# A change to a kernel

A Trainium2 kernel in raw Bass. Each change is traced through the code before it is run; then its result is given, and at the end why.

## The inputs

From the reference program:

~~~python
kernel_name = 'mk_gnn_resnorm_d2_gnn_r8_0943e0'
~~~

The reference program's inputs, by name, type and shape:

~~~text
x: float32 [12500, 64]
src: int32 [200000]
dst: int32 [200000]
edge_attr_32: float32 [200000, 32]
L0_gnn_u: float32 [1]
L0_gnn_W1f: float32 [96, 128]
L0_gnn_b1f: float32 [128]
L0_gnn_W2f: float32 [128, 64]
L0_gnn_b2f: float32 [64]
L0_gnn_W1p: float32 [96, 128]
L0_gnn_b1p: float32 [128]
L0_gnn_W2p: float32 [128, 64]
L0_gnn_b2p: float32 [64]
L0_gnn_Wc1: float32 [128, 128]
L0_gnn_bc1: float32 [128]
L0_gnn_Wc2: float32 [128, 64]
L0_gnn_bc2: float32 [64]
L1_gnn_Wl0: float32 [64, 64]
L1_gnn_bl0: float32 [64]
L1_gnn_Wr0: float32 [64, 64]
L1_gnn_Wl1: float32 [64, 64]
L1_gnn_bl1: float32 [64]
L1_gnn_Wr1: float32 [64, 64]
~~~

## The kernel

This version passes the check below. Parts that the changes do not touch are left out, as marked.

~~~python
from contextlib import ExitStack
import concourse.bass as bass
from concourse import mybir
F32 = mybir.dt.float32
I32 = mybir.dt.int32
ALU = mybir.AluOpType
ACT = mybir.ActivationFunctionType
AX_X = mybir.AxisListType.X
P = 128
N = 12500
E = 200000
D = 64
DE = 32
H = 128
TILES = 4
GROUP = TILES * P
GROUPS = -(-E // GROUP)
LAST = E - GROUP
OVERLAP = (GROUPS - 1) * GROUP - LAST
PAIRS = (GROUPS - 1) // 2
W = 64
NW = N + W
CH = 500
CP, CQ = 125, 4
CHUNKS = N // CH
NB = 3
ROWS = 12800
ZCOLS = ROWS * D // P
XFIRST = 6
LOADS = [98, 98, 98, GROUPS - 3 * 98]
# ... lines 31 to 33 left out
def build(nc, x, src, dst, ea, W1f, b1f, W2f, b2f, W1p, b1p, W2p, b2p, Wc1, bc1, Wc2, bc2,
          Wl0, bl0, Wr0, Wl1, bl1, Wr1, out):
    future = [nc.dram_tensor(f"future{q}", [ROWS, D], F32).ap() for q in range(TILES)]
# ... lines 37 to 42 left out
    with ctx:
# ... lines 44 to 66 left out
        bank = [ps(f"bank{i}", [P, 512]) for i in range(8)]
# ... lines 68 to 75 left out
        dump = sb("dump", [P, 1])
        dump_i = sb("dump_i", [P, 1], I32)
        eps = sb("eps", [P, 1])
        w1px = sb("w1px", [D + 1, H])
        w1fx = sb("w1fx", [D, H])
        w1pe = sb("w1pe", [W + DE, H])
        w2f = sb("w2f", [H, D])
        w2p = sb("w2p", [H, D])
        b2frow = sb("b2frow", [P, D])
        b2pcol = sb("b2pcol", [D, 1])
        wc1 = sb("wc1", [2 * D, H])
        bc1col = sb("bc1col", [H, 1])
        wc2 = sb("wc2", [H, D])
        bc2col = sb("bc2col", [D, 1])
        wc2c = sb("wc2c", [H, D])
# ... lines 91 to 95 left out
        src_i = sb("src_i", [P, GROUPS, TILES], I32)
        rel0 = sb("rel0", [P, GROUPS, TILES])
        rel = sb("rel", [P, GROUPS, TILES])
        base0 = sb("base0", [1, GROUPS])
        base = sb("base", [1, GROUPS])
        base_i = sb("base_i", [1, GROUPS], I32)
# ... lines 102 to 110 left out
        WEIGHTS = [
            (w1px[0:D, :], W1p[0:D, :]), (w1px[D:D + 1, :], row(b1p)), (w1fx[:, :], W1f[0:D, :]),
            (w1pe[W:W + DE, :], W1p[D:D + DE, :]), (w2f[:, :], W2f), (w2p[:, :], W2p),
            (b2frow[:, :], row(b2f).to_broadcast([P, D])), (b2pcol[:, :], col1(b2p)),
# ... lines 115 to 129 left out
        spans = tmp("spans", [1, GROUPS])
# ... lines 131 to 139 left out
        wc2T = tmp("wc2T", [D, H])
# ... lines 141 to 147 left out
        with nc.Block() as block:
# ... lines 149 to 170 left out
            def _(pool):
# ... lines 172 to 185 left out
                nc.gpsimd.tensor_copy(dump[:, :], dump_i[:, :]).then_inc(s_const, 1)
                pool.wait_ge(sA_zero, 1)
                for q in range(TILES):
                    half = future[q].rearrange("(h p r) d -> h p (r d)", h=2, p=P)
# ... lines 190 to 196 left out
            def _(act):
# ... lines 198 to 206 left out
                for c in range(CHUNKS):
# ... lines 208 to 210 left out
                    act.copy(natural(chunkT[:, c % NB, :]), slots(bank[c % 2][0:D, 0:CH])).then_inc(sA_T, 1)
            @block.tensor
            def _(pe):
                def turn_x(c):
# ... lines 215 to 217 left out
                    for q in range(CQ):
                        last = pe.transpose(bank[c % 2][0:D, q * CP:(q + 1) * CP],
                                            xin[:, c % NB, q * D:(q + 1) * D], ident[0:CP, 0:CP])
                    last.then_inc(sA_t, 1)
                def turn_indices(k, frm, c):
# ... lines 223 to 226 left out
                    for q in range(TILES):
                        last = pe.transpose(bank[2 + k % 2][:, q * size:(q + 1) * size], v[:, q, :],
                                            ident[0:size, 0:size])
                    last.then_inc(s_turn, 1)
# ... lines 231 to 239 left out
                for c, size in enumerate(LOADS):
                    pe.transpose(bank[4][0:1, g0:g0 + size], low[0:size, c:c + 1], ident[0:size, 0:size])
                    last = pe.transpose(bank[5][0:1, g0:g0 + size], span[0:size, c:c + 1], ident[0:size, 0:size])
                    g0 += size
                last.then_inc(s_rowt, 1)
# ... lines 245 to 250 left out
                pe.transpose(bank[6][0:D, 2 * H:3 * H], wc2[:, :], ident[:, :]).then_inc(s_wt, 1)
                pe.wait_ge(s_wtc, 1)
                pe.wait_ge(s_centre, 1)
                pe.matmul(bank[7][:, 0:D], wc2T[:, :], centre[:, :], start=True, stop=True)
                pe.matmul(bank[7][0:1, D:2 * D], bc2col[:, :], centre[:, :], start=True, stop=True).then_inc(s_wc, 1)
            @block.vector
            def _(dve):
                dve.wait_ge(s_idx[0], 16 * 5)
                for p0, p1, c0, c1 in parts:
                    dve.tensor_copy(dst_f[p0:p1, c0:c1, :], dst_g[p0:p1, c0:c1, :]).then_inc(s_float, 1)
                dve.wait_ge(s_float, 2)
                for p0, p1, c0, c1 in parts:
                    dve.tensor_reduce(low[p0:p1, c0:c1], dst_f[p0:p1, c0:c1, :], AX_X, ALU.min).then_inc(s_ext, 1)
                    dve.tensor_reduce(high[p0:p1, c0:c1], dst_f[p0:p1, c0:c1, :], AX_X, ALU.max).then_inc(s_ext, 1)
                dve.wait_ge(s_ext, 4)
                for c in range(4):
                    dve.tensor_scalar(dst_f[0:LOADS[c], c, :], dst_f[0:LOADS[c], c, :], low[0:LOADS[c], c:c + 1],
                                      None, ALU.subtract).then_inc(s_rel, 1)
                for p0, p1, c0, c1 in parts:
                    dve.tensor_tensor(span[p0:p1, c0:c1], high[p0:p1, c0:c1], low[p0:p1, c0:c1],
                                      ALU.subtract).then_inc(s_rel, 1)
                dve.wait_ge(s_idx[1], 16 * 5)
                for p0, p1, c0, c1 in parts:
                    dve.tensor_copy(src_f[p0:p1, c0:c1, :], src_g[p0:p1, c0:c1, :]).then_inc(s_float, 1)
                dve.wait_ge(s_float, 4)
                dve.wait_ge(s_const, 7)
                dve.tensor_tensor(centre[:, :], ident[0:D, 0:D], mean[:, :], ALU.subtract).then_inc(s_centre, 1)
                dve.wait_ge(s_centre, 1)
                dve.tensor_scalar(xc[0:D, :], centre[:, :], 2.0, None, ALU.mult)
                k = 0
                g0 = 0
                for c, size in enumerate(LOADS):
                    for to in (rel0, src_i):
                        dve.wait_ge(s_turn, k + 1)
                        t = bank[2 + k % 2][:, 0:TILES * size].rearrange("p (q g) -> p q g", q=TILES)
                        dve.tensor_copy(to[:, g0:g0 + size, :].rearrange("p g q -> p q g"), t).then_inc(s_turned, 1)
                        k += 1
                    g0 += size
                dve.wait_ge(s_turned, 8)
                dve.memset(rel0[0:OVERLAP // TILES, GROUPS - 1, :], -1.0e6).then_inc(s_turned, 1)
                dve.wait_ge(s_rowt, 1)
                dve.tensor_copy(base0[:, :], bank[4][0:1, 0:GROUPS]).then_inc(s_turned, 1)
                dve.tensor_copy(spans[:, :], bank[5][0:1, 0:GROUPS]).then_inc(s_row, 1)
                dve.wait_ge(s_row, 1)
                dve.tensor_reduce(widest[:, :], spans[:, :], AX_X, ALU.max).then_inc(s_row, 1)
                dve.wait_ge(s_row, 2)
                dve.tensor_copy(widest_i[:, :], widest[:, :]).then_inc(s_row, 1)
                dve.wait_ge(s_row, 3)
                dve.tensor_single_scalar(more_i[:, :], widest_i[:, :], W.bit_length() - 1, ALU.logical_shift_right).then_inc(s_row, 1)
                dve.wait_ge(s_row, 4)
                dve.tensor_scalar(rounds_i[:, :], more_i[:, :], 1, None, ALU.add).then_inc(s_row, 1)
                dve.wait_ge(s_turned, 10)
                dve.tensor_copy(rel[:, :, :], rel0[:, :, :])
                dve.tensor_copy(base[:, :], base0[:, :])
                dve.wait_ge(s_wt, 1)
                dve.tensor_copy(wc2T[:, :], bank[6][0:D, 2 * H:3 * H]).then_inc(s_wtc, 1)
                turned = bank[6][0:D, 0:4 * D].rearrange("p (l a d) -> p l a d", l=2, a=2)
                dve.tensor_copy(wlT[:, :, :], turned[:, :, 0, :])
                dve.tensor_copy(wrT[0:D, :, :], turned[:, :, 1, :])
                dve.wait_ge(s_wc, 1)
                dve.tensor_copy(wc2c[:, :], bank[7][:, 0:D])
                dve.tensor_copy(xc[D:D + 1, :], bank[7][0:1, D:2 * D])
        next_stage()
        rounds = nc.values_load(rounds_i[0:1, 0:1], min_val=1, max_val=N // W + 1)
        srcm = tmp("srcm", [P, GROUPS, TILES])
        inwin = tmp("inwin", [P, GROUPS, TILES])
        comb = tmp("comb", [P, 2, TILES, W + DE])
        xwin = tmp("xwin", [D, 2, W])
        wwin = tmp("wwin", [W + DE + 1, 2, H])
        gbuf = tmp("gbuf", [P, 2, TILES, D])
        srcT = tmp("srcT", [D + 1, 2, GROUP])
        skey = tmp("skey", [P, 2, TILES])
        equal = tmp("equal", [P, 2, TILES, P])
        later = tmp("later", [P, 2, TILES])
        away = tmp("away", [P, 2, TILES])
        pick = tmp("pick", [P, 2, TILES])
        sidx = tmp("sidx", [P, 2, TILES], I32)
        featT = tmp("featT", [W + DE + 1, 2, GROUP])
        hidf = tmp("hidf", [H, 2, GROUP])
        msg = tmp("msg", [P, 2, TILES, D])
# ... lines 331 to 337 stand in the diff
            return edge_sems[-1]
        s_prep = esem("s_prep")
        s_wedge = esem("s_wedge")
        s_ea = [esem(f"s_ea{b}") for b in range(2)]
        s_win = [esem(f"s_win{b}") for b in range(2)]
        s_gat = [sem(f"s_gat{b}") for b in range(2)]
        s_sc = [sem(f"s_sc{q}") for q in range(TILES)]
        gathered = [16 * TILES * (PAIRS + 1), 16 * TILES * PAIRS]
        added = 16 * GROUPS
        s_open = esem("s_open")
        s_scdone = esem("s_scdone")
        s_pe_open = esem("s_pe_open")
        s_sp_open = esem("s_sp_open")
        s_gidx = esem("s_gidx")
        s_sm = esem("s_sm")
        s_oh = esem("s_oh")
        s_eu = esem("s_eu")
        s_away = esem("s_away")
        s_pick = esem("s_pick")
        s_sidx = esem("s_sidx")
        s_msb = esem("s_msb")
        s_ones = esem("s_ones")
        s_W = esem("s_W")
        s_wwin = esem("s_wwin")
        s_X = esem("s_X")
        s_srcT = esem("s_srcT")
        s_pslope = esem("s_pslope")
        s_acc = esem("s_acc")
        s_stk = esem("s_stk")
        s_slope = esem("s_slope")
        s_hf = esem("s_hf")
        s_hp = esem("s_hp")
        s_sb = esem("s_sb")
        s_R = esem("s_R")
        s_T = esem("s_T")
        s_F = esem("s_F")
        s_P = esem("s_P")
        s_M = esem("s_M")
        s_D = esem("s_D")
        s_S = esem("s_S")
        def over_groups(eng, step, first=0):
            step(0, 0, 0, True)
            step(1, 0, 1, True)
            with eng.Fori(1, PAIRS) as i:
                step(2 * i, i, 0, False)
                step(2 * i + 1, i, 1, False)
            step(GROUPS - 1, PAIRS, 0, False)
        def final(g):
            return isinstance(g, int) and g == GROUPS - 1
        def windows(dve, done):
            dve.tensor_scalar(base_i[:, :], base[:, :], float(N), None, ALU.min).then_inc(done, 1)
        def next_windows(dve):
            dve.tensor_scalar(rel[:, :, :], rel[:, :, :], -float(W), None, ALU.add)
            dve.tensor_scalar(base[:, :], base[:, :], float(W), None, ALU.add)
        ea_main = ea[0:(GROUPS - 1) * GROUP, :].rearrange("(g p q) f -> g p q f", p=P, q=TILES)
        ea_last = ea[LAST:E, :].rearrange("(p q) f -> p q f", q=TILES)
        window_b = window[:, :].unsqueeze(1).to_broadcast([P, TILES, W])
        with nc.Fori(0, rounds) as r:
            with nc.Block() as block:
                @block.sync
                def _(sp):
                    for b in range(2):
                        sp.dma_start(wwin[W:W + DE, b, :], W1f[D:D + DE, :]).then_inc(s_wedge, 16)
                        sp.dma_start(wwin[W + DE:W + DE + 1, b, :], row(b1f)).then_inc(s_wedge, 16)
                    sp.wait_ge(s_prep, 4)
                    def step(g, pair, b, early):
                        if not early:
                            sp.wait_ge(s_T, g - 1)
                        sp.dma_start(comb[:, b, :, W:W + DE], ea_last if final(g) else ea_main[g]).then_inc(s_ea[b], 16)
                        at = sp.value_load(base_i[0:1, g:g + 1] if isinstance(g, int)
                                            else base_i[0:1, bass.DynSlice(g, 1)], min_val=0, max_val=N)
                        if not early:
                            sp.wait_ge(s_W, g - 1)
                        sp.sem_inc(s_sp_open, 1)
                        sp.dma_start(xwin[:, b, :], xT[:, bass.DynSlice(at, W)]).then_inc(s_win[b], 16)
                    over_groups(sp, step)
                @block.gpsimd
                def _(pool):
                    def gathers(b):
                        for q in range(TILES):
# ... lines 418 to 423 stand in the diff
                    gathers(0)
                    def step(g, pair, b, early):
                        if not final(g):
                            if not (isinstance(g, int) and g == 0):
                                pool.wait_ge(s_X, g)
                            pool.wait_ge(s_gidx, g + 2)
# ... lines 430 to 446 stand in the diff
                def _(dve):
                    dve.tensor_copy(gidx[:, 0, :], src_i[:, 0, :]).then_inc(s_gidx, 1)
                    windows(dve, s_prep)
                    dve.tensor_single_scalar(inwin[:, :, :], rel[:, :, :], 0.0, ALU.is_ge).then_inc(s_prep, 1)
                    dve.tensor_scalar(srcm[:, :, :], src_i[:, :, :], dump[:, 0:1], None, ALU.subtract).then_inc(s_prep, 1)
                    dve.wait_ge(s_prep, 3)
                    dve.scalar_tensor_tensor(out=inwin[:, :, :], in0=rel[:, :, :], scalar=float(W), in1=inwin[:, :, :],
                                             op0=ALU.is_lt, op1=ALU.mult).then_inc(s_prep, 1)
                    dve.wait_ge(s_prep, 4)
                    dve.tensor_tensor(srcm[:, :, :], srcm[:, :, :], inwin[:, :, :], ALU.mult).then_inc(s_prep, 1)
                    dve.wait_ge(s_prep, 5)
                    dve.tensor_scalar(srcm[:, :, :], srcm[:, :, :], dump[:, 0:1], None, ALU.add).then_inc(s_prep, 1)
                    dve.wait_ge(s_prep, 6)
                    def col(t, g):
                        return t[:, g, :] if isinstance(g, int) else t[:, bass.DynSlice(g, 1), :].rearrange("p a q -> p (a q)")
                    def add_sums(g):
                        at = dve.value_load(base_i[0:1, g:g + 1] if isinstance(g, int)
                                            else base_i[0:1, bass.DynSlice(g, 1)], min_val=0, max_val=N)
                        if not (isinstance(g, int) and g == 0):
                            dve.wait_ge(s_acc, 2 * g)
                        dve.wait_ge(s_S, g + 1)
                        v = acc[:, bass.DynSlice(at, W)]
# ... lines 469 to 474 stand in the diff
                        if not early:
                            dve.wait_ge(s_R, g - 1)
                        dve.tensor_copy(skey[:, b, :], col(srcm, g)).then_inc(s_sm, 1)
                        if not early:
                            dve.wait_ge(s_S, g - 1)
                        dve.tensor_tensor(comb[:, b, :, 0:W], window_b,
                                          col(rel, g).unsqueeze(2).to_broadcast([P, TILES, W]),
# ... lines 482 to 487 stand in the diff
                        for q in range(TILES):
                            dve.scalar_tensor_tensor(out=equal[:, b, q, :], in0=psR[:, q * P:(q + 1) * P],
                                                     scalar=skey[:, b, q:q + 1], in1=triu[:, :],
                                                     op0=ALU.is_equal, op1=ALU.mult,
# ... lines 492 to 518 stand in the diff
                        act.wait_ge(s_T, g + 1)
                        act.copy(featT[0:W + DE, b, :], psT[0:W + DE, :]).then_inc(s_stk, 1)
                        act.wait_ge(s_W, g + 1)
# ... lines 522 to 527 stand in the diff
                        act.activation(hidf[:, b, :], psF[:, :], ACT.Copy, scale=SLOPE).then_inc(s_slope, 1)
                        if not early:
# ... lines 530 to 540 stand in the diff
                        if not (isinstance(g, int) and g == 0):
                            pe.wait_ge(s_acc, 2 * g)
                        pe.wait_ge(s_hp, g + 1)
                        for q in range(TILES):
                            pe.matmul(psS[:, 0:W], hidp[:, b, q * P:(q + 1) * P], comb[:, b, q, 0:W],
                                      start=(q == 0), stop=(q == TILES - 1))
                        for q in range(TILES):
# ... lines 548 to 553 stand in the diff
                        first = isinstance(g, int) and g == 0
                        if not first:
                            pe.wait_ge(s_eu, 4 * g)
                        pe.wait_ge(s_sm, g + 1)
                        for q in range(TILES):
                            last = pe.transpose(psR[:, q * P:(q + 1) * P],
                                                skey[:, b, q:q + 1].to_broadcast([P, P]), ident[:, :])
                        last.then_inc(s_R, 1)
                        pe.wait_ge(s_ea[b], 16 * pair + 16)
                        if not first:
                            pe.wait_ge(s_stk, g)
                        pe.wait_ge(s_oh, g + 1)
                        for q in range(TILES):
# ... lines 567 to 576 stand in the diff
                        if not first:
                            pe.wait_ge(s_srcT, g)
                        pe.sem_inc(s_pe_open, 1)
# ... lines 580 to 585 stand in the diff
                        pe.wait_ge(s_stk, g + 1)
                        pe.matmul(psF[:, :], wwin[:, b, :], featT[:, b, :], start=True, stop=True).then_inc(s_F, 1)
                        if not first:
                            pe.wait_ge(s_hp, g)
                        pe.wait_ge(s_srcT, g + 1)
                        for q in range(TILES):
                            tile = slice(q * P, (q + 1) * P)
# ... lines 593 to 615 stand in the diff
            for t in range(CHUNKS + len(works) - 1):
                for s in reversed(range(len(works))):
                    if works[s] and 0 <= t - s < CHUNKS:
                        works[s](t - s)
        def buffers(where, *shapes):
            return [tmp(f"{where}_{name}", [rows, NB, n]) for name, rows, n in shapes]
        x1_c = x1.rearrange("(c p q) d -> c p (q d)", p=CP, q=CQ)
        h1_c = h1.rearrange("(c p q) d -> c p (q d)", p=CP, q=CQ)
        out_c = out.rearrange("(c p q) d -> c p (q d)", p=CP, q=CQ)
        future_c = [f[0:N, :].rearrange("(c p q) d -> c p (q d)", p=CP, q=CQ) for f in future]
        def chunk(t, c):
            return t[:, c * CH:(c + 1) * CH]
        def stored(sems, c, each=1):
            return sems[c % NB], 16 * each * (c // NB)
        def all_stored(eng, sems, each=1):
            for b in range(NB):
                eng.wait_ge(sems[b], 16 * each * len(range(b, CHUNKS, NB)))
        def by_slot(t):
            return t.rearrange("p (q d) -> p q d", q=CQ)
        def per_node(t):
            return t.unsqueeze(2).to_broadcast([CP, CQ, D])
        fut = tmp("fut", [CP, NB, TILES, CQ * D])
        fsum, past, flow, hidc, xT_b, yc, sq, var, x1T_b, rows = buffers(
            "c", ("fsum", CP, CQ * D), ("past", D, CH), ("flow", 2 * D, CH), ("hidc", H, CH), ("xTb", D + 1, CH),
            ("yc", CP, CQ * D), ("sq", CP, CQ * D), ("var", CP, CQ), ("x1Tb", D, CH), ("rows", CP, CQ * D))
        (c_ones, c_s1, c_s2, c_sum, c_P, c_C, c_past, c_max, c_inv, c_I, c_flow, c_F, c_fT, c_H, c_hb, c_hc, c_O, c_yc,
         c_sq, c_var, c_sd, c_rs, c_rows, c_T, c_x1T) = [tsem(f"c_{i}") for i in range(25)]
        c_fut = [tsem(f"c_fut{b}") for b in range(NB)]
        c_xT = [tsem(f"c_xT{b}") for b in range(NB)]
        c_stT = [tsem(f"c_stT{b}") for b in range(NB)]
        c_st = [tsem(f"c_st{b}") for b in range(NB)]
        psP, psFu, psH, psO, psTr, psC, psI = bank[0:7]
        with nc.Block() as block:
            @block.sync
            def _(sp):
                def load_futures(c):
                    if c >= NB:
                        sp.wait_ge(c_sum, c - NB + 1)
                    for k in range(TILES):
                        sp.dma_start(fut[:, c % NB, k, :], future_c[k][c]).then_inc(c_fut[c % NB], 16)
                def load_x(c):
                    if c >= NB:
                        sp.wait_ge(c_O, c - NB + 1)
                    sp.dma_start(xT_b[0:D, c % NB, :], xT[:, c * CH:(c + 1) * CH]).then_inc(c_xT[c % NB], 16)
                def store_rows(c):
                    sp.wait_ge(c_rows, c + 1)
                    sp.dma_start(x1_c[c], rows[:, c % NB, :]).then_inc(c_st[c % NB], 16)
                def store_T(c):
                    sp.wait_ge(c_x1T, c + 1)
                    sp.dma_start(x1T[c], x1T_b[:, c % NB, :]).then_inc(c_stT[c % NB], 16)
                stages(load_futures, None, load_x, None, None, None, None, store_rows, store_T)
                all_stored(sp, c_st)
                all_stored(sp, c_stT)
            @block.gpsimd
            def _(pool):
                def sum_tables(c):
                    b = c % NB
                    pool.wait_ge(c_fut[b], 16 * TILES * (c // NB + 1))
                    if c >= NB:
                        pool.wait_ge(c_F, c - NB + 1)
                    pool.tensor_tensor(fsum[:, b, :], fut[:, b, 0, :], fut[:, b, 1, :], ALU.add).then_inc(c_s1, 1)
                    pool.wait_ge(c_s1, c + 1)
                    pool.tensor_tensor(fsum[:, b, :], fsum[:, b, :], fut[:, b, 2, :], ALU.add).then_inc(c_s2, 1)
                    pool.wait_ge(c_s2, c + 1)
                    pool.tensor_tensor(fsum[:, b, :], fsum[:, b, :], fut[:, b, 3, :], ALU.add).then_inc(c_sum, 1)
                def clear_sums(c):
                    pool.wait_ge(c_P, c + 1)
                    pool.memset(chunk(acc[0:D, :], c), 0.0)
                pool.memset(acc[0:D, N:NW], 0.0)
                pool.tensor_copy(rel[:, :, :], rel0[:, :, :])
                pool.tensor_copy(base[:, :], base0[:, :])
                stages(None, sum_tables, None, clear_sums)
            @block.vector
            def _(dve):
                dve.memset(xT_b[D:D + 1, :, :], 1.0).then_inc(c_ones, 1)
                def past_side(c):
                    b = c % NB
                    if c >= NB:
                        dve.wait_ge(c_flow, c - NB + 1)
                    dve.wait_ge(c_P, c + 1)
                    dve.scalar_tensor_tensor(out=past[:, b, :], in0=chunk(cnt, c), scalar=b2pcol[:, 0:1],
                                             in1=psP[0:D, 0:CH], op0=ALU.mult, op1=ALU.add).then_inc(c_past, 1)
# ... lines 698 to 701 left out
                def past_mean(c):
# ... lines 703 to 707 left out
                    dve.tensor_tensor(natural(flow[0:D, b, :]), natural(past[:, b, :]), slots(psI[0:D, 0:CH]),
                                      ALU.mult).then_inc(c_flow, 1)
                def leaky(c):
                    b = c % NB
                    dve.wait_ge(c_hb, c + 1)
                    dve.scalar_tensor_tensor(out=hidc[:, b, :], in0=hidc[:, b, :], scalar=SLOPE, in1=hidc[:, b, :],
                                             op0=ALU.mult, op1=ALU.max).then_inc(c_hc, 1)
                def variance(c):
# ... lines 716 to 719 left out
                    dve.tensor_reduce(var[:, b, :], by_slot(sq[:, b, :]), AX_X, ALU.add).then_inc(c_var, 1)
                def normal(c):
# ... lines 722 to 728 left out
                    dve.tensor_tensor(by_slot(rows[:, b, :]), by_slot(yc[:, b, :]), per_node(var[:, b, :]),
                                      ALU.mult).then_inc(c_rows, 1)
                stages(None, past_side, past_mean, leaky, None, variance, normal)
            @block.scalar
            def _(act):
                def future_side(c):
# ... lines 735 to 737 left out
                    act.copy(natural(flow[D:2 * D, c % NB, :]), slots(psFu[0:D, 0:CH])).then_inc(c_fT, 1)
# ... lines 739 to 743 left out
                def centred(c):
# ... lines 745 to 750 left out
                    act.copy(yc[:, b, :], psO[0:CP, 0:CQ * D]).then_inc(c_yc, 1)
# ... lines 752 to 755 left out
                def turned(c):
# ... lines 757 to 759 left out
                    act.copy(natural(x1T_b[:, c % NB, :]), slots(psTr[0:D, 0:CH])).then_inc(c_x1T, 1)
                stages(None, None, future_side, hidden, centred, deviation, None, turned)
            @block.tensor
            def _(pe):
                pe.wait_ge(c_ones, 1)
                def past_side(c):
# ... lines 766 to 771 left out
                    for q in range(CQ):
                        last = pe.transpose(psC[0:CP, q:q + 1], v[:, q, :], ident[0:1, 0:1])
                    last.then_inc(c_C, 1)
                def spread_inverse(c):
# ... lines 776 to 778 left out
                    for q in range(CQ):
                        last = pe.transpose(psI[0:D, q * CP:(q + 1) * CP], inv[:, c, q:q + 1].to_broadcast([CP, D]),
                                            ident[0:CP, 0:CP])
                    last.then_inc(c_I, 1)
# ... lines 783 to 785 left out
                    for q in range(CQ):
                        last = pe.transpose(psFu[0:D, q * CP:(q + 1) * CP], fsum[:, c % NB, q * D:(q + 1) * D],
                                            ident[0:CP, 0:CP])
                    last.then_inc(c_F, 1)
# ... lines 790 to 795 left out
                def centred(c):
# ... lines 797 to 801 left out
                    for q in range(CQ):
                        o = psO[0:CP, q * D:(q + 1) * D]
                        pe.matmul(o, natural(hidc[:, b, :])[:, q, :], wc2c[:, :], start=True, stop=False)
                        last = pe.matmul(o, natural(xT_b[:, b, :])[:, q, :], xc[:, :], start=False, stop=True)
                    last.then_inc(c_O, 1)
                def turn_back(c):
# ... lines 808 to 810 left out
                    for q in range(CQ):
                        last = pe.transpose(psTr[0:D, q * CP:(q + 1) * CP], rows[:, c % NB, q * D:(q + 1) * D],
                                            ident[0:CP, 0:CP])
                    last.then_inc(c_T, 1)
                stages(None, past_side, spread_inverse, hidden, centred, None, None, turn_back)
        next_stage()
        for layer in range(2):
# ... lines 818 to 830 left out
            t_S = lsem("S")
            t_acc = lsem("acc")
            with nc.Fori(0, rounds) as r:
                with nc.Block() as block:
                    @block.gpsimd
                    def _(pool):
                        def step(g, pair, b, early):
                            pool.wait_ge(t_gidx, g + 1)
                            if not early:
                                pool.wait_ge(t_S, g - 1)
                            pool.sem_inc(t_open, 1)
                            for q in range(TILES):
                                pool.indirect_dma_start(
                                    out=gb1[:, b, q, :], out_offset=None, in_=frm[:, :],
                                    in_offset=bass.IndirectOffsetOnAxis(ap=gidx[:, b, q:q + 1], axis=0)).then_inc(t_gat[b], 16)
                        over_groups(pool, step)
                    @block.vector
                    def _(dve):
                        windows(dve, t_prep)
                        dve.wait_ge(t_prep, 1)
                        def col(t, g):
                            return t[:, g, :] if isinstance(g, int) else t[:, bass.DynSlice(g, 1), :].rearrange("p a q -> p (a q)")
                        def add_sums(g, b):
                            at = dve.value_load(base_i[0:1, g:g + 1] if isinstance(g, int)
                                                else base_i[0:1, bass.DynSlice(g, 1)], min_val=0, max_val=N)
                            if not (isinstance(g, int) and g == 0):
                                dve.wait_ge(t_acc, g)
                            dve.wait_ge(t_S, g + 1)
                            v = acc[0:D, bass.DynSlice(at, W)]
                            dve.tensor_tensor(v, v, bank[b][0:D, 0:W], ALU.add).then_inc(t_acc, 1)
                        def step(g, pair, b, early):
                            if not early:
                                dve.wait_ge(t_S, g - 1)
                            dve.tensor_copy(gidx[:, b, :], col(src_i, g)).then_inc(t_gidx, 1)
                            dve.tensor_tensor(oneh[:, b, :, :], window_b,
                                              col(rel, g).unsqueeze(2).to_broadcast([P, TILES, W]),
                                              ALU.is_equal).then_inc(t_oh, 1)
                            if not (isinstance(g, int) and g == 0):
                                add_sums(g - 1, 1 - b)
                        over_groups(dve, step)
                        add_sums(GROUPS - 1, 0)
                        next_windows(dve)
                    @block.tensor
                    def _(pe):
                        def step(g, pair, b, early):
                            if not early:
# ... lines 877 to 879 left out
                            pe.sem_inc(t_open, 1)
                            for q in range(TILES):
                                last = pe.matmul(bank[b][0:D, 0:W], gb1[:, b, q, :], oneh[:, b, q, :],
                                                 start=(q == 0), stop=(q == TILES - 1))
                            last.then_inc(t_S, 1)
# ... lines 885 to 890 left out
            if layer == 1:
                res, y, yc, ysq, tot, var, last_b = buffers(
                    L, ("res", CP, CQ * D), ("y", CP, CQ * D), ("yc", CP, CQ * D), ("ysq", CP, CQ * D), ("tot", CP, CQ),
                    ("var", CP, CQ), ("last", CP, CQ * D))
# ... lines 895 to 901 left out
            with nc.Block() as block:
# ... lines 903 to 937 left out
                if layer == 1:
                    @block.gpsimd
                    def _(pool):
                        def residual(c):
# ... lines 942 to 946 left out
                            pool.tensor_tensor(y[:, b, :], rows[:, b, :], res[:, b, :], ALU.add).then_inc(u_y, 1)
# ... lines 948 to 957 left out
                def _(dve):
                    dve.memset(own[D:D + 1, :, :], 1.0).then_inc(u_ones, 1)
                    def combine(c):
                        b = c % NB
                        dve.wait_ge(u_A, c + 1)
                        dve.tensor_tensor(by_slot(t_b[:, b, :]), by_slot(psA[0:CP, 0:CQ * D]), per_node(inv[:, c, :]),
                                          ALU.mult).then_inc(u_t, 1)
# ... lines 965 to 968 left out
                        dve.tensor_tensor(h_b[:, b, :], t_b[:, b, :], psB[0:CP, 0:CQ * D], ALU.add).then_inc(u_h, 1)
                    def length(c):
                        b = c % NB
                        dve.wait_ge(u_hsq, c + 1)
                        dve.tensor_reduce(norm[:, b, :], by_slot(hsq[:, b, :]), AX_X, ALU.add).then_inc(u_n2, 1)
                    def unit(c):
# ... lines 975 to 985 left out
                        dve.scalar_tensor_tensor(out=by_slot(rows[:, b, :]), in0=by_slot(h_b[:, b, :]), scalar=0.0,
                                                 in1=per_node(norm[:, b, :]), op0=ALU.max, op1=ALU.mult).then_inc(u_rows, 1)
                    def mean_y(c):
# ... lines 989 to 992 left out
                        dve.tensor_reduce(tot[:, b, :], by_slot(y[:, b, :]), AX_X, ALU.add).then_inc(u_tot, 1)
                        dve.wait_ge(u_tot, c + 1)
                        dve.tensor_scalar(tot[:, b, :], tot[:, b, :], 1.0 / D, None, ALU.mult).then_inc(u_mean, 1)
                    def variance(c):
                        b = c % NB
                        dve.wait_ge(u_ysq, c + 1)
                        dve.tensor_reduce(var[:, b, :], by_slot(ysq[:, b, :]), AX_X, ALU.add).then_inc(u_var, 1)
                    def normal(c):
# ... lines 1001 to 1007 left out
                        dve.tensor_tensor(by_slot(last_b[:, b, :]), by_slot(yc[:, b, :]), per_node(var[:, b, :]),
                                          ALU.mult).then_inc(u_last, 1)
# ... lines 1010 to 1014 left out
                def _(act):
# ... lines 1016 to 1025 left out
                    def turned(c):
# ... lines 1027 to 1029 left out
                        act.copy(natural(hT_b[:, c % NB, :]), slots(psTr[0:D, 0:CH])).then_inc(u_hT, 1)
# ... lines 1031 to 1045 left out
                def _(pe):
                    pe.wait_ge(u_ones, 1)
                    def products(c):
# ... lines 1049 to 1052 left out
                        for q in range(CQ):
                            last = pe.matmul(psA[0:CP, q * D:(q + 1) * D], v[:, q, :], wlT[:, layer, :],
                                             start=True, stop=True)
                        last.then_inc(u_A, 1)
# ... lines 1057 to 1060 left out
                        for q in range(CQ):
                            last = pe.matmul(psB[0:CP, q * D:(q + 1) * D], v[:, q, :], wrT[:, layer, :],
                                             start=True, stop=True)
                        last.then_inc(u_B, 1)
                    def turn_back(c):
# ... lines 1066 to 1068 left out
                        for q in range(CQ):
                            last = pe.transpose(psTr[0:D, q * CP:(q + 1) * CP], rows[:, c % NB, q * D:(q + 1) * D],
                                                ident[0:CP, 0:CP])
                        last.then_inc(u_T, 1)
# ... lines 1073 to 1098 left out
~~~

## The check

Each version is built for the chip and then run in the instruction-level simulator with its race detector on. The run must end, and the outputs must be finite and agree with the reference within bounds. A version can fail by a data race, a semaphore race, a deadlock, NaN or inf, wrong values, a read of memory that it has not written, or a refusal by the build. The simulator fills memory that was never written with NaN and refuses most reads of bytes that still belong to an earlier tile.

## Change 1, to the kernel above

~~~diff
--- before.py
+++ after.py
@@ -331,7 +331,7 @@
         sbuf = tmp("sbuf", [P, 2, TILES, D])
         hidp = tmp("hidp", [P, 2, GROUP])
         psR, psT, psF, psP, psM, psD, psS, psX = bank
-        psW = psM[0:W, TILES * D:TILES * D + H]
+        psW = psD[0:W, TILES * D:TILES * D + H]
         edge_sems = []
         def esem(name):
             edge_sems.append(stage[0].enter_context(nc.semaphore(name)))
@@ -418,6 +418,18 @@
                             pool.indirect_dma_start(
                                 out=gbuf[:, b, q, :], out_offset=None, in_=x[:, :],
                                 in_offset=bass.IndirectOffsetOnAxis(ap=gidx[:, b, q:q + 1], axis=0)).then_inc(s_gat[b], 16)
+                    def scatters(g, b):
+                        if not (isinstance(g, int) and g == 0):
+                            for q in range(TILES):
+                                pool.wait_ge(s_sc[q], r * added + 16 * g)
+                        pool.wait_ge(s_sidx, g + 1)
+                        pool.wait_ge(s_sb, g + 1)
+                        pool.sem_inc(s_scdone, 1)
+                        for q in range(TILES):
+                            pool.indirect_dma_start(
+                                out=future[q][:, :],
+                                out_offset=bass.IndirectOffsetOnAxis(ap=sidx[:, b, q:q + 1], axis=0),
+                                in_=sbuf[:, b, q, :], in_offset=None, compute_op=ALU.add).then_inc(s_sc[q], 16)
                     pool.memset(featT[W + DE:W + DE + 1, :, :], 1.0).then_inc(s_ones, 1)
                     pool.memset(srcT[D:D + 1, :, :], 1.0).then_inc(s_ones, 1)
                     pool.wait_ge(s_gidx, 1)
@@ -430,17 +442,9 @@
                             pool.sem_inc(s_open, 1)
                             gathers(1 - b)
                         if not (isinstance(g, int) and g == 0):
-                            for q in range(TILES):
-                                pool.wait_ge(s_sc[q], r * added + 16 * g)
-                        pool.wait_ge(s_sidx, g + 1)
-                        pool.wait_ge(s_sb, g + 1)
-                        pool.sem_inc(s_scdone, 1)
-                        for q in range(TILES):
-                            pool.indirect_dma_start(
-                                out=future[q][:, :],
-                                out_offset=bass.IndirectOffsetOnAxis(ap=sidx[:, b, q:q + 1], axis=0),
-                                in_=sbuf[:, b, q, :], in_offset=None, compute_op=ALU.add).then_inc(s_sc[q], 16)
+                            scatters(g - 1, 1 - b)
                     over_groups(pool, step)
+                    scatters(GROUPS - 1, 0)
                     for q in range(TILES):
                         pool.wait_ge(s_sc[q], r * added + added)
                 @block.vector
@@ -469,6 +473,19 @@
                         dve.tensor_tensor(v, v, psS[:, 0:W], ALU.add).then_inc(s_acc, 1)
                         v = cnt[:, bass.DynSlice(at, W)]
                         dve.tensor_tensor(v, v, psS[0:D, W:2 * W], ALU.add).then_inc(s_acc, 1)
+                    def messages(g, b):
+                        dve.wait_ge(s_M, g + 1)
+                        dve.tensor_tensor(msg[:, b, :, :], psM[:, 0:TILES * D].rearrange("p (q d) -> p q d", q=TILES),
+                                          b2frow[:, :].unsqueeze(1).to_broadcast([P, TILES, D]),
+                                          ALU.add).then_inc(s_msb, 1)
+                        dve.wait_ge(s_away, g + 1)
+                        dve.wait_ge(s_eu, 4 * g + 4)
+                        dve.scalar_tensor_tensor(out=pick[:, b, :], in0=later[:, b, :], scalar=1.0, in1=away[:, b, :],
+                                                 op0=ALU.is_equal, op1=ALU.mult).then_inc(s_pick, 1)
+                        if not (isinstance(g, int) and g < 2):
+                            dve.wait_ge(s_scdone, g)
+                        dve.wait_ge(s_pick, g + 1)
+                        dve.tensor_scalar(sidx[:, b, :], pick[:, b, :], dump[:, 0:1], None, ALU.add).then_inc(s_sidx, 1)
                     def step(g, pair, b, early):
                         if not final(g):
                             dve.tensor_copy(gidx[:, 1 - b, :], col(src_i, g + 1)).then_inc(s_gidx, 1)
@@ -482,6 +499,8 @@
                                           ALU.is_equal).then_inc(s_oh, 1)
                         dve.wait_ge(s_sm, g + 1)
                         dve.tensor_scalar(away[:, b, :], skey[:, b, :], dump[:, 0:1], None, ALU.subtract).then_inc(s_away, 1)
+                        if not (isinstance(g, int) and g == 0):
+                            messages(g - 1, 1 - b)
                         if not early:
                             dve.wait_ge(s_D, g - 1)
                         dve.wait_ge(s_R, g + 1)
@@ -492,27 +511,21 @@
                                                      accum_out=later[:, b, q:q + 1]).then_inc(s_eu, 1)
                         if not (isinstance(g, int) and g == 0):
                             add_sums(g - 1)
-                        dve.wait_ge(s_away, g + 1)
-                        dve.wait_ge(s_eu, 4 * g + 4)
-                        dve.scalar_tensor_tensor(out=pick[:, b, :], in0=later[:, b, :], scalar=1.0, in1=away[:, b, :],
-                                                 op0=ALU.is_equal, op1=ALU.mult).then_inc(s_pick, 1)
-                        if not early:
-                            dve.wait_ge(s_scdone, g)
-                        dve.wait_ge(s_pick, g + 1)
-                        dve.tensor_scalar(sidx[:, b, :], pick[:, b, :], dump[:, 0:1], None, ALU.add).then_inc(s_sidx, 1)
                         dve.wait_ge(s_slope, g + 1)
                         dve.tensor_tensor(hidf[:, b, :], hidf[:, b, :], psF[:, :], ALU.max).then_inc(s_hf, 1)
-                        dve.wait_ge(s_M, g + 1)
-                        dve.tensor_tensor(msg[:, b, :, :], psM[:, 0:TILES * D].rearrange("p (q d) -> p q d", q=TILES),
-                                          b2frow[:, :].unsqueeze(1).to_broadcast([P, TILES, D]),
-                                          ALU.add).then_inc(s_msb, 1)
                         dve.wait_ge(s_pslope, g + 1)
                         dve.tensor_tensor(hidp[:, b, :], hidp[:, b, :], psP[:, :], ALU.max).then_inc(s_hp, 1)
                     over_groups(dve, step)
+                    messages(GROUPS - 1, 0)
                     add_sums(GROUPS - 1)
                     next_windows(dve)
                 @block.scalar
                 def _(act):
+                    def summed(g, b):
+                        if not (isinstance(g, int) and g < 2):
+                            act.wait_ge(s_scdone, g)
+                        act.wait_ge(s_D, g + 1)
+                        act.copy(sbuf[:, b, :, :], psD[:, 0:TILES * D].rearrange("p (q d) -> p q d", q=TILES)).then_inc(s_sb, 1)
                     def step(g, pair, b, early):
                         if not early:
                             act.wait_ge(s_P, g - 1)
@@ -522,6 +535,8 @@
                         act.copy(wwin[0:W, b, :], psW).then_inc(s_wwin, 1)
                         act.wait_ge(s_X, g + 1)
                         act.copy(srcT[0:D, b, :], psX[0:D, :]).then_inc(s_srcT, 1)
+                        if not (isinstance(g, int) and g == 0):
+                            summed(g - 1, 1 - b)
                         if not early:
                             act.wait_ge(s_M, g - 1)
                         act.wait_ge(s_F, g + 1)
@@ -530,11 +545,8 @@
                             act.wait_ge(s_S, g - 1)
                         act.wait_ge(s_P, g + 1)
                         act.activation(hidp[:, b, :], psP[:, :], ACT.Copy, scale=SLOPE).then_inc(s_pslope, 1)
-                        if not early:
-                            act.wait_ge(s_scdone, g)
-                        act.wait_ge(s_D, g + 1)
-                        act.copy(sbuf[:, b, :, :], psD[:, 0:TILES * D].rearrange("p (q d) -> p q d", q=TILES)).then_inc(s_sb, 1)
                     over_groups(act, step)
+                    summed(GROUPS - 1, 0)
                 @block.tensor
                 def _(pe):
                     def sums(g, b):
@@ -548,6 +560,25 @@
                             last = pe.matmul(psS[0:D, W:2 * W], ones[:, :], comb[:, b, q, 0:W],
                                              start=(q == 0), stop=(q == TILES - 1))
                         last.then_inc(s_S, 1)
+                    def messages(g, b):
+                        if not (isinstance(g, int) and g == 0):
+                            pe.wait_ge(s_msb, g)
+                        pe.wait_ge(s_hf, g + 1)
+                        for q in range(TILES):
+                            last = pe.matmul(psM[:, q * D:(q + 1) * D], hidf[:, b, q * P:(q + 1) * P], w2f[:, :],
+                                             start=True, stop=True)
+                        last.then_inc(s_M, 1)
+                    def equal_sums(g, b):
+                        if not (isinstance(g, int) and g == 0):
+                            pe.wait_ge(s_sb, g)
+                        if not final(g):
+                            pe.wait_ge(s_wwin, g + 2)
+                        pe.wait_ge(s_eu, 4 * g + 4)
+                        pe.wait_ge(s_msb, g + 1)
+                        for q in range(TILES):
+                            last = pe.matmul(psD[:, q * D:(q + 1) * D], equal[:, b, q, :], msg[:, b, q, :],
+                                             start=True, stop=True)
+                        last.then_inc(s_D, 1)
                     pe.wait_ge(s_wedge, 64)
                     pe.wait_ge(s_ones, 2)
                     def step(g, pair, b, early):
@@ -567,10 +598,12 @@
                             last = pe.transpose(psT[0:W + DE, q * P:(q + 1) * P], comb[:, b, q, :], ident[:, :])
                         last.then_inc(s_T, 1)
                         if not first:
-                            sums(g - 1, 1 - b)
+                            messages(g - 1, 1 - b)
                         pe.wait_ge(s_win[b], 16 * pair + 16)
                         if not first:
                             pe.wait_ge(s_wwin, g)
+                        if not early:
+                            pe.wait_ge(s_sb, g - 1)
                         pe.sem_inc(s_pe_open, 1)
                         pe.matmul(psW, xwin[:, b, :], w1fx[:, :], start=True, stop=True).then_inc(s_W, 1)
                         pe.wait_ge(s_gat[b], r * gathered[b] + (64 * pair + 64))
@@ -580,6 +613,9 @@
                         for q in range(TILES):
                             last = pe.transpose(psX[0:D, q * P:(q + 1) * P], gbuf[:, b, q, :], ident[:, :])
                         last.then_inc(s_X, 1)
+                        if not first:
+                            sums(g - 1, 1 - b)
+                            equal_sums(g - 1, 1 - b)
                         if not first:
                             pe.wait_ge(s_hf, g)
                         pe.wait_ge(s_wwin, g + 1)
@@ -593,23 +629,10 @@
                             pe.matmul(psP[:, tile], featT[W:W + DE, b, tile], w1pe[W:W + DE, :], start=True, stop=False)
                             last = pe.matmul(psP[:, tile], srcT[:, b, tile], w1px[:, :], start=False, stop=True)
                         last.then_inc(s_P, 1)
-                        if not first:
-                            pe.wait_ge(s_msb, g)
-                        pe.wait_ge(s_hf, g + 1)
-                        for q in range(TILES):
-                            last = pe.matmul(psM[:, q * D:(q + 1) * D], hidf[:, b, q * P:(q + 1) * P], w2f[:, :],
-                                             start=True, stop=True)
-                        last.then_inc(s_M, 1)
-                        if not first:
-                            pe.wait_ge(s_sb, g)
-                        pe.wait_ge(s_eu, 4 * g + 4)
-                        pe.wait_ge(s_msb, g + 1)
-                        for q in range(TILES):
-                            last = pe.matmul(psD[:, q * D:(q + 1) * D], equal[:, b, q, :], msg[:, b, q, :],
-                                             start=True, stop=True)
-                        last.then_inc(s_D, 1)
                     over_groups(pe, step)
+                    messages(GROUPS - 1, 0)
                     sums(GROUPS - 1, 0)
+                    equal_sums(GROUPS - 1, 0)
             clear(edge_sems)
         next_stage()
         def stages(*works):
~~~

### Trace

1. The hunks in order.
- `psW` moves from `psM` to columns 256:384 of bank `psD`.
- Pool: `scatters(g, b)` is factored out. Step g now runs `scatters(g - 1, 1 - b)`, with a tail for group 390. It touches `sidx`, `sbuf`, `s_sc`, `s_sidx`, `s_sb`, `s_scdone`.
- Vector: `messages(g, b)` holds the `msg`, `pick` and `sidx` work. Step g runs it for g-1, before `equal` of g, with a tail.
- Scalar: `summed` (the `psD` to `sbuf` copy) runs for g-1 after `srcT`, with a tail.
- Tensor: `messages` (`psM`) for g-1 runs after the `psT` transposes, with a new `s_sb >= g - 1` before `psW`. `sums(g-1)` moves to after `psX`, followed by `equal_sums(g-1)`, which has a new `s_wwin` wait. Tails follow.

2. Loop bounds: 200000/512 rounds up to GROUPS = 391, so PAIRS = 195. Steps are 0 and 1, then 2i and 2i+1 for i = 1..194 (2..389), then 390 with b = 0. The delayed slot `1 - b` is 0 for group 0, 1 for group 1, 1 for group 389. The tails use slot 0 for group 390, which matches its parity.

3. Is bank `psD` shared safely? `psW` covers 128 fp32 columns after 256, so it ends at 384 of 512. Users are TensorE (two writers) and ScalarE (two readers). VectorE reads only `psM`, `psF`, `psP`, `psR`, `psS`.
- Write of `psW` at step g against the scalar read `summed(g-2)`: `pe.wait_ge(s_sb, g - 1)` requires groups 0..g-2 copied. Step 2 needs 1, step 390 needs 389. At steps 0 and 1 no `equal_sums` has run, so skipping it leaves nothing unordered.
- Write of `psW` against the previous `psW` read: `s_wwin >= g`.
- `equal_sums(g-1)` in step g against the read of `psW` of g: `pe.wait_ge(s_wwin, g + 2)` with g-1 gives g+1, the copy of group g. The tail (390) skips it, but step 390 has already passed `pe.wait_ge(s_wwin, g + 1)` = 391 before its `psF` matmul.
- `equal_sums(g)` against `summed(g-1)`: `s_sb >= g`.
Each of the four pairs has its own wait.

4. Accumulate flags: a `start=True` matmul clears has_written bits over the bank and written quadrants, not data. Both `psW` and every `psD` slice are single start-and-stop matmuls, so no open sum is lost. The two `psS` groups remain one after the other.

5. `psM`: `messages(g)` on TensorE waits `s_msb >= g`, the vector read of g-1. `hidf` slot: scalar step g writes after `s_M >= g - 1`, which means the matmuls of g-2 are done. In step 3 it needs 2, which TensorE produces in step 2. `s_hf >= g + 1` covers the data.

6. `msg` slot reuse: vector `messages(g)` overwrites the slot read by `equal_sums(g-2)`, which needs `s_D >= g - 1`. The function has no such wait. Could group 2 overwrite too early? It runs in step 3, after vector step 2 passed `dve.wait_ge(s_D, g - 1)` = 1. The tail for 390 follows step 390's wait for 389. From group 2 on, step g waits `s_D >= g - 1`, and `messages(g)` runs only after that step, so the order exists.

7. `equal`: step g overwrites after `s_D >= g - 1`, and its readers are `equal_sums(g-2)`. `later` and `away` alternate slots. `away` of g is written before `messages(g-1)`, but to the other slot. The old value in its own slot was used in `messages(g-2)`, during step g-1, and the `s_pick` wait there covers that read. The RAW waits remain: `s_away >= g+1`, `s_eu >= 4g+4`, `s_pick >= g+1`. When `s_away` is one ahead, its increments still come from one in-order engine.

8. `sidx` and `sbuf`: `scatters(h)` waits every `s_sc[q]` for 16h, then raises `s_scdone` to h+1. Group g needs the scatter of g-2 landed. `s_scdone >= g` means `scatters(g-1)` has passed its wait for 16(g-1), hence groups 0..g-2 landed. The guard `g < 2` skips group 0. Group 1 arrives as the expression 2i-1 and waits for 1, which `scatters(0)` supplies in pool step 1. The full 16 per table arrives before the next accumulate, so the table updates do not overlap.

9. `gidx`: vector step g overwrites slot 1-b, read by gathers of g-1, with no wait of its own. Vector step g-1 ended after `s_pslope >= g`. That needed `s_P`, `s_srcT`, `s_X` of g-1, and `s_X` needed the full `s_gat`. Unaltered by the change. `gbuf` has `s_X >= g` before the gathers of g+1.

10. `comb`: the window half is overwritten after `s_S >= g - 1`, i.e. `sums(g-2)`, which follows its `psT` transposes on TensorE. `sums(g-1)` still waits `s_hp` and `s_acc`. `hidp` is guarded by `s_S >= g - 1`.

11. Deadlock, middle step g, assuming step g-1 complete except where noted. Vector issues `gidx`, `skey`, `comb`, `away`. TensorE does `psR` (`s_eu >= 4g`, from step g-1), `psT`, then `messages(g-1)` (`s_hf >= g`, from vector step g-1). Vector `messages(g-1)` needs `s_M >= g` and `s_scdone >= g-1`. The latter comes from `scatters(g-2)` in pool step g-1, which needs `s_sidx` and `s_sb` of g-1, both from step g-1. TensorE then does `psW`, `psX` (gathers of g issued in pool step g-1, ahead of its scatter), and `sums(g-1)`. `equal_sums(g-1)` needs `s_wwin` g+1, `s_msb` g, `s_eu` 4g: all available without waiting on `psF`. Scalar `summed(g-1)` needs `s_D` g, already supplied, then handles `psF`, which TensorE issues next. Vector `equal`, `add_sums(g-1)` and `hidf` follow. No cycle.

12. Start: step 0 has no delayed work on any engine. Step 1 on vector waits `s_M >= 1`, which TensorE gives after `psT` of group 1, with `s_hf` 1 from step 0. The pool's gathers for 1 are in step 0. End: TensorE messages(390), vector messages(390) with `s_scdone >= 390` from `scatters(389)` in pool step 390, then sums, `equal_sums`, `summed`, `scatters(390)`. The pool waits for `added` = 16·391, matching 391 scatters.

13. `pick`, `msg` and `sidx` are written before their first read in each slot. No new tensor is allocated, and every moved operand keeps its shape and engine. Scatter values keep the same group pairing of `sidx`, `sbuf` and slot, so the sums are unchanged.

14. Weighing: no fault was found. The riskiest new access is the `psW` matmul into the bank that ScalarE reads for `sbuf`, closed by `pe.wait_ge(s_sb, g - 1)`, with its mirror closed by `pe.wait_ge(s_wwin, g + 2)`. The remaining risk is the builder's handling of a few more runtime wait values, on which the Trainium skill does not say. The forecast is that the version passes.

Verdict before the run: it passes the check (chance of passing: 90 in 100).

### Result

The version passed the check.

## Why change 1 passed

A near version failed with a data race:

~~~text
PsumBankConflict: PSUM bank conflict (core 0): DVE READ(bank4) and the earlier PE WRITE(bank4) both use PSUM bank 4, partitions 0-31, and nothing orders them: the earlier instruction is PE instruction #182 and engine DVE is only synchronized with PE instructions through #181.
Prior Instruction I-1384 :  PE Matmult out=[dt.float32@bank4_set+256:[[512, 64], [1, 128]]] in=[dt.float32@w1fx_set:[[128, 64], [1, 128]], dt.float32@xwin_set+64:[[128, 64], [1, 64]]] start_tensor_calc=True stop_tensor_calc=True tile_size=(64, 64) tile_position=(0, 0)  update:S[s_W]++1
[cut]
~~~

From that version to this one:

~~~diff
--- before.py
+++ after.py
@@ -332,5 +332,5 @@
         hidp = tmp("hidp", [P, 2, GROUP])
         psR, psT, psF, psP, psM, psD, psS, psX = bank
-        psW = psM[0:W, TILES * D:TILES * D + H]
+        psW = psD[0:W, TILES * D:TILES * D + H]
         edge_sems = []
         def esem(name):
@@ -572,4 +572,6 @@
                         if not (isinstance(g, int) and g == 0):
                             pe.wait_ge(s_sb, g)
+                        if not final(g):
+                            pe.wait_ge(s_wwin, g + 2)
                         pe.wait_ge(s_eu, 4 * g + 4)
                         pe.wait_ge(s_msb, g + 1)
@@ -601,4 +603,6 @@
                         if not first:
                             pe.wait_ge(s_wwin, g)
+                        if not early:
+                            pe.wait_ge(s_sb, g - 1)
                         pe.sem_inc(s_pe_open, 1)
                         pe.matmul(psW, xwin[:, b, :], w1fx[:, :], start=True, stop=True).then_inc(s_W, 1)
~~~

Delaying the message work by one group takes away the order that let `psW` share a bank with the message sums. Before the change, TensorE's wait `pe.wait_ge(s_msb, g + 1)` for `psD` came before the next group's `psW` matmul, so VectorE had already read `psM`. Now `messages(g - 1, 1 - b)` writes `psM`, `psW` of group g follows, and the `s_msb` wait stands later, in `equal_sums`.

The near version kept `psW` in `psM`, which is bank 4. Its message names that pair: the PE write is the `xwin` by `w1fx` matmul at `bank4_set+256`, PE #182. DVE was ordered only through #181, likely the last message matmul behind `dve.wait_ge(s_M, g + 1)`.

This version uses `psW = psD[0:W, TILES * D:TILES * D + H]`, which VectorE never reads. ScalarE reads both parts of bank 5, and two waits cover it: `pe.wait_ge(s_sb, g - 1)` puts the `sbuf` copy of g-2 before the `psW` write of g, and `pe.wait_ge(s_wwin, g + 2)` puts the `wwin` copy of g before `equal_sums(g - 1)`. Removing either wait alone is not run. The rule that two engines in one bank and quadrant must be ordered comes from the message and from the Trainium skill on PSUM.

The trace in hindsight. Step 3 decided it: it paired both writers of bank `psD` with both ScalarE reads and found a wait for each. Step 3 did not say why `psW` had to leave `psM`; the near run supplies that: the `s_msb` wait now comes after the `psW` matmul. The pass settles, for the simulator, the open doubt of step 14 about the builder and the deadlock walk of steps 11 and 12. It leaves the behaviour on a chip open.

To carry over. When one stage of a pipelined loop is delayed by a group, recheck every PSUM bank that two stages share: the wait that ordered a reader before the next write may now stand after that write.
